# A change to a kernel

A Trainium2 kernel in raw Bass. Each change is traced through the code before it is run; then its result is given, and at the end why.

## The kernel

This version passes the check below. Parts that the changes do not touch are left out, as marked.

~~~python
from contextlib import ExitStack, contextmanager
import concourse.bass as bass
from concourse import mybir
ALU = mybir.AluOpType
ACT = mybir.ActivationFunctionType
AX = mybir.AxisListType.X
F32 = mybir.dt.float32
F32R = mybir.dt.float32r
I32 = mybir.dt.int32
U32 = mybir.dt.uint32
ds = bass.ds
P = 128
EPS = 1e-5
TOP = 2
DMA = 16
# ... lines 16 to 21 left out
class Steps:
    def __init__(self, eng, sem):
        self.eng, self.sem, self.n, self.base = eng, sem, 0, 0
    def mark(self, ins):
        ins.then_inc(self.sem, 1)
        self.n += 1
    def wait(self, apart=None):
        if apart:
            apart(self.eng, self.sem, self.base + self.n)
        else:
            self.eng.wait_ge(self.sem, self.base + self.n)
    @contextmanager
    def loop(self, trips, per):
        before = self.n
        with self.eng.Fori(0, trips) as i:
            self.base = i * per
            yield i
        assert self.n - before == per, f"{self.n - before} steps in the body, not {per}"
        self.base, self.n = 0, before + trips * per
def build_program(nc, x, ctx, Wq, bq, Wk, bk, router_w, gate_w, up_w, down_w, in_w, conv_w, conv_b,
                  xp_w, dtp_w, dtp_b, A_log, D_skip, gate2_w, w1, b1, w2, b2, out):
    B, L, DM = x.shape
    C = ctx.shape[2]
    CK = C // P
    T = L // P
    NT = B * T
    K = DM // P
    E, _, F = gate_w.shape
    FH = F // 2
    NS = A_log.shape[1]
    DI = in_w.shape[0]
    DC = DI // P
    R = dtp_w.shape[1]
    TAPS = conv_w.shape[2]
    XD = R + 2 * NS
    E2, _, FF = w1.shape
# ... lines 58 to 65 left out
    x1_dram = dram("x1_spill", [NT, P, DM])
# ... lines 67 to 71 left out
    top = ExitStack()
    with top:
        def sem(name):
            return top.enter_context(nc.semaphore(name))
        def sb(stack, name, shape, dt=F32):
            return stack.enter_context(nc.sbuf_tensor(name, shape, dt))
        PS = [top.enter_context(nc.psum_tensor(f"bank{i}", [P, 512], F32)) for i in range(8)]
        ident = sb(top, "ident", [P, P])
        ones = sb(top, "ones", [P, P])
        gate2T = sb(top, "gate2T", [P, K, E2])
        minus_half = sb(top, "minus_half", [P, T])
# ... lines 83 to 87 left out
        iota_e = sb(top, "iota_e", [P, E])
        logits = sb(top, "logits", [P, NT, E2])
        rwf = sb(top, "rwf", [P, TOP, NT])
        lidx = sb(top, "lidx", [P, 8], U32)
        a = ExitStack()
        DT = sb(a, "DT", [P, B, DC, L])
        DTU = sb(a, "DTU", [P, B, DC, L])
        ctxT = sb(a, "ctxT", [P, CK, B * L])
        U = sb(a, "U", [P, DC, L])
        wqkT = sb(a, "wqkT", [P, 2, CK, P])
        routerW = sb(a, "routerW", [P, K, E])
# ... lines 99 to 106 stand in the diff
        SC = sb(a, "SC", [P, NT, E])
        rwt = sb(a, "rwt", [P, TOP, NT])
        pos = sb(a, "pos", [P, TOP, NT], I32)
        slot_tok = sb(a, "slot_tok", [P, SLOT_TILES], I32)
# ... lines 111 to 153 stand in the diff
        I8 = sb(r, "I8", [P, NT, 8], U32)
        IF = sb(r, "IF", [P, TOP, NT])
        OH = sb(r, "OH", [P, TOP, NT, E])
        MM = sb(r, "MM", [P, NT, E])
        PX = sb(r, "PX", [P, NT + 1, E])
        PO = sb(r, "PO", [P, NT, E])
        PSEL = sb(r, "PSEL", [P, TOP, NT, E])
        posf = sb(r, "posf", [P, TOP, NT])
        cnt = sb(r, "cnt", [P, E])
        cnti = sb(r, "cnti", [P, E], I32)
        tiles = sb(r, "tiles", [P, E])
        incl = sb(r, "incl", [P, E])
        off = sb(r, "off", [P, E])
        iota_j = sb(r, "iota_j", [P, SLOT_TILES])
        cmpj = sb(r, "cmpj", [P, SLOT_TILES, E])
# ... lines 169 to 174 left out
        r.close()
        f = ExitStack()
        WGU = [sb(f, f"WGU{i}", [P, K, 2, F]) for i in range(2)]
        WD = [sb(f, f"WD{i}", [FH, 2, DM]) for i in range(2)]
        XG = [sb(f, f"XG{i}", [P, DM]) for i in range(2)]
        XGT = [sb(f, f"XGT{i}", [P, K, P]) for i in range(2)]
# ... lines 181 to 203 left out
        loh = sb(g, "loh", [P, TOP, E2])
        ltmp = sb(g, "ltmp", [P, TOP, NT, E2])
        lme = sb(g, "lme", [P, NT])
        lden = sb(g, "lden", [P, NT])
        g.close()
        a.close()
        h = ExitStack()
        W1R = sb(h, "W1R", [P, TOP, K, FF])
        W2R = sb(h, "W2R", [P, TOP, FT, DM])
        W1H = [sb(h, f"W1H{i}", [P, K, P], F32R) for i in range(2)]
        W1L = [sb(h, f"W1L{i}", [P, K, P], F32R) for i in range(2)]
        W2H = [sb(h, f"W2H{i}", [P, DM], F32R) for i in range(2)]
        W2L = [sb(h, f"W2L{i}", [P, DM], F32R) for i in range(2)]
        XS = sb(h, "XS", [P, K, L])
        XSH = sb(h, "XSH", [P, K, L], F32R)
        XSL = sb(h, "XSL", [P, K, L], F32R)
# ... lines 220 to 222 left out
        O = sb(h, "O", [P, T, DM])
        b1n = sb(h, "b1n", [FT, TOP, P])
        b1T = sb(h, "b1T", [P, TOP, FT])
        b2b = sb(h, "b2b", [P, TOP, DM])
        h.close()
        nat_loaded = sem("nat_loaded")
        ctx_loaded = sem("ctx_loaded")
# ... lines 230 to 236 stand in the diff
        set_c = sem("set_c")
# ... lines 238 to 250 stand in the diff
        ln_ready = sem("ln_ready")
        dt_ready = sem("dt_ready")
        xb_loaded = sem("xb_loaded")
        var_ready = sem("var_ready")
        rstd_ready = sem("rstd_ready")
        xn_ready = sem("xn_ready")
        qk_ready = sem("qk_ready")
        qk_copied = sem("qk_copied")
        t_ready = sem("t_ready")
        t_copied = sem("t_copied")
# ... lines 261 to 265 left out
        x1_ready = sem("x1_ready")
        x1_stored = sem("x1_stored")
        xn1_ready = sem("xn1_ready")
        xn1_stored = sem("xn1_stored")
        score_ready = sem("score_ready")
        score_copied = sem("score_copied")
# ... lines 272 to 354 left out
        def wait_apart(eng, sem_, value):
            if not isinstance(value, int):
                reg = wait_regs.setdefault(eng.engine, None) or eng.alloc_register(f"wait_value_{len(wait_regs)}")
                wait_regs[eng.engine] = reg
                eng.reg_mov(reg, value)
                eng.wait_ge(const_ready, 2)
                value = reg
            eng.wait_ge(sem_, value)
        def bank(i, parts, cols):
            return PS[i][0:parts, 0:cols]
        setup = [
            ([nat_qk[:, w, k * P:(k + 1) * P] for w in range(2) for k in range(CK)], P,
             P, wqkT[:].rearrange("p w k c -> p (w k c)")),
            *[([nat_in[:, c, k * P:(k + 1) * P] for c in range(DC)], P, P, inT[:, k, :]) for k in range(CK)],
            ([nat_xp[:, c * P:(c + 1) * P] for c in range(DC)], XD, P, xpT[:].rearrange("p c x -> p (c x)")),
            ([nat_dtp[:, c, :] for c in range(DC)], P, R, dtpT[:]),
            ([nat_g2[:, k * P:(k + 1) * P] for k in range(K)], E2, P, gate2T[:].rearrange("p k e -> p (k e)")),
            *[([nat_ctx[:, b * T + t, k * P:(k + 1) * P] for t in range(T)], P, P,
# ... lines 373 to 377 left out
        def _(sp):
            with nc.allow_non_contiguous_dma(reason="a few hundred words of weights"):
                sp.dma_start(nat_qk[:, 0, :], Wq).then_inc(nat_loaded, DMA)
                sp.dma_start(nat_qk[:, 1, :], Wk).then_inc(nat_loaded, DMA)
                sp.dma_start(nat_in[:], in_w.rearrange("(c p) k -> p c k", p=P)).then_inc(nat_loaded, DMA)
                sp.dma_start(nat_ctx[:], ctx.rearrange("b (t p) c -> p (b t) c", p=P)).then_inc(ctx_loaded, DMA)
                sp.dma_start(nat_xp[:], xp_w).then_inc(nat_loaded, DMA)
                sp.dma_start(nat_dtp[:], dtp_w.rearrange("(c p) r -> p c r", p=P)).then_inc(nat_loaded, DMA)
                sp.dma_start(nat_g2[:], gate2_w).then_inc(nat_loaded, DMA)
                sp.dma_start(nat_A[:], A_log.rearrange("(c p) n -> p c n", p=P)).then_inc(nat_loaded, DMA)
                sp.dma_start(convW[:], conv_w.rearrange("(c p) o t -> p c (o t)", p=P)).then_inc(nat_loaded, DMA)
                sp.dma_start(convB[:], conv_b.rearrange("(c p) -> p c", p=P)).then_inc(nat_loaded, DMA)
                sp.dma_start(dtB[:], dtp_b.rearrange("(c p) -> p c", p=P)).then_inc(nat_loaded, DMA)
                sp.dma_start(skip[:], D_skip.rearrange("(c p) -> p c", p=P)).then_inc(nat_loaded, DMA)
                sp.dma_start(qkb[:, 0:1], bq.rearrange("(p o) -> p o", o=1)).then_inc(nat_loaded, DMA)
                sp.dma_start(qkb[:, 1:2], bk.rearrange("(p o) -> p o", o=1)).then_inc(nat_loaded, DMA)
# ... lines 394 to 414 stand in the diff
                sp.wait_ge(hc_ready, b * NS + (n + 1))
                sp.dma_start(Cb[n % BC_RING][:], bc_dram[ds(b, 1), NS + n, :].to_broadcast([P, L])).then_inc(cb_loaded[n % BC_RING], DMA)
            def load_u(b):
                sp.dma_start(U[:].rearrange("p c l -> p (c l)"),
                             u_dram[ds(b, 1)].rearrange("b p f -> (b p) f")).then_inc(ul_loaded, DMA)
            def load_expert(j0, n):
                j = j0 + n
                e = sp.value_load(tile_exp[0:1, ds(j, 1)], min_val=0, max_val=E - 1)
                sp.wait_ge(up_ready, j + 1)
                w = WGU[n % 2]
                sp.dma_start(w[:, :, 0, :], gate_w[ds(e, 1)].rearrange("e (p k) f -> (e p) k f", p=P)).then_inc(gu_loaded[n % 2], DMA)
# ... lines 426 to 433 stand in the diff
                if n == NS // 2:
                    sp.wait_ge(slots_set, TOP * NT * DMA)
                    sp.dma_start(slotf[:], slot_dram.rearrange("(j p) o -> j (p o)", p=P)).then_inc(slots_loaded, DMA)
            sp.wait_ge(tex_ready, 1)
            sp.wait_ge(slots_ready, 1)
            with sp.Fori(1, B) as b:
# ... lines 440 to 445 left out
            def load_x1(b):
                sp.dma_start(X1[:], x1_dram[ds(b * T, T)].rearrange("t p d -> p t d")).then_inc(x1_loaded, DMA)
# ... lines 448 to 458 left out
            sp.sem_inc(x3_stored, DMA)
            sp.sem_inc(xt3_stored, DMA)
# ... lines 461 to 472 left out
            for k in range(TOP):
                sp.dma_start(b1n[:, k, :], b1[ds(ev[k], 1)].rearrange("e (c p) -> (e c) p", p=P)).then_inc(b1_loaded, DMA)
                sp.dma_start(b2b[:, k, :], b2[ds(ev[k], 1), :].to_broadcast([P, DM])).then_inc(b1_loaded, DMA)
# ... lines 476 to 496 left out
        def _(pool):
            step = Steps(pool, pool_step)
            pool.memset(zslots[:], 0.0).then_inc(const_ready, 1)
            step.mark(pool.memset(ident[:], 0.0))
            step.mark(pool.memset(ones[:], 1.0))
            step.wait()
            pool.affine_select(out=ident[:], in_=ident[:], compare_op=ALU.not_equal, fill=1.0, base=0,
                               pattern=[[-1, P]], channel_multiplier=1).then_inc(const_ready, 1)
            pool.memset(minus_half[:], -0.5).then_inc(const_ready, 1)
            pool.iota(iota_e[:], pattern=[[1, E]], base=0, channel_multiplier=0,
                      allow_small_or_imprecise_dtypes=True).then_inc(const_ready, 1)
            pool.memset(XP[:], 0.0).then_inc(const_ready, 1)
# ... lines 509 to 520 stand in the diff
                      allow_small_or_imprecise_dtypes=True).then_inc(const_ready, 1)
            pool.iota(tokid[:], pattern=[[P, NT]], base=0, channel_multiplier=1,
                      allow_small_or_imprecise_dtypes=True).then_inc(const_ready, 1)
            pool.wait_ge(const_ready, 8)
            pool.wait_ge(slots_zeroed, DMA)
# ... lines 526 to 530 left out
            pool.sem_inc(dbu_ready, BC_RING)
            def dbu(b, n):
# ... lines 533 to 538 left out
                pool.tensor_tensor(S[n % S_RING][:], DTU[:, ds(b, 1), :, :].rearrange("p b c l -> p (b c) l"),
                                   Bb[n % BC_RING][:].rearrange("p (o l) -> p o l", o=1).to_broadcast([P, DC, L]),
                                   ALU.mult).then_inc(dbu_ready, 1)
# ... lines 542 to 549 left out
            pool.wait_ge(dt_ready, B)
# ... lines 551 to 576 left out
            def rstd_and_gate(b):
                pool.wait_ge(var2_ready, b + 1)
                pool.tensor_tensor(rstd[:], vare[:], minus_half[:], ALU.pow).then_inc(rstd2_ready, 1)
                for c in range(DC):
                    wait_apart(pool, zt_ready, b * DC + (c + 1))
                    pool.tensor_tensor(ZT[:, c, :], ZT[:, c, :], DTU[:, ds(b, 1), c, :].rearrange("p b l -> p (b l)"),
                                       ALU.mult).then_inc(gate_ready, 1)
# ... lines 584 to 603 left out
            with pool.Fori(0, B - 2) as b:
# ... lines 605 to 608 left out
            with pool.Fori(0, B) as tb:
                with pool.Fori(0, TOP) as e:
                    it = pool.snap(tb * (TOP * FT) + e * FT)
                    for f in range(FT):
                        pool.wait_ge(w1h_ready, it + (f + 1))
                        pool.tensor_tensor(W1L[f % 2][:],
                                           W1R[:, ds(e, 1), :, f * P:(f + 1) * P].rearrange("p e k f -> p (e k) f"),
                                           W1H[f % 2][:].bitcast(F32), ALU.subtract).then_inc(w1l_ready, 1)
                        pool.wait_ge(w2h_ready, it + (f + 1))
                        pool.tensor_tensor(W2L[f % 2][:], W2R[:, ds(e, 1), f, :].rearrange("p e d -> p (e d)"),
# ... lines 619 to 668 stand in the diff
                u = b * NS + n
                wait_apart(act, scan_done, u + 1)
                for c in range(DC):
                    ins = act.activation(
                        dA[n % A_RING][:, c, 1:], DT[:, ds(b, 1), c, 1:].rearrange("p b l -> p (b l)"),
                        ACT.Exp, scale=negA[:, c, n:n + 1])
                ins.then_inc(da_ready, 1)
            def copy_xg(j0, n):
                j = j0 + n
                act.wait_ge(xgt_ready, j + 3)
                act.copy(XGT[n % 2][:], PS[4][:].rearrange("p (k t) -> p k t", k=K)).then_inc(xgt_copied, 1)
            def tanh_g(j0, n):
                act.wait_ge(up_ready, j0 + (n + 3))
                act.activation(TG[n % 2][:], PS[5][:, 0:F], ACT.Tanh, scale=0.5).then_inc(tg_ready, 1)
            def copy_ht(j0, n):
                act.wait_ge(ht_ready, j0 + (n + 1))
                act.copy(HT[n % 2][:], PS[6][0:FH, 0:2 * P].rearrange("p (k t) -> p k t", k=2)).then_inc(ht_copied, 1)
            def copy_y(j0, n):
# ... lines 687 to 689 left out
                act.copy(YT[n % 2][:], PS[7][:]).then_inc(yt_ready, 1)
# ... lines 691 to 694 left out
            act.wait_ge(dt_ready, B)
# ... lines 696 to 699 left out
            act.sem_inc(yt_ready, 1)
            act.sem_inc(yt_stored, DMA)
# ... lines 702 to 727 left out
            def silu_z(b):
                for c in range(DC):
                    act.wait_ge(zn_ready, b * DC + (c + 1))
                    act.activation(ZT[:, c, :], ZN[:, c, :], ACT.Silu).then_inc(zt_ready, 1)
            def combine_act(b, ahead):
# ... lines 733 to 735 left out
                for t in range(T):
                    act.wait_ge(t3_ready, b * T + (T + t + 1))
                    act.copy(XT3[:, :, t * P:(t + 1) * P],
                             PS[4 + t % 2][:].rearrange("p (k c) -> p k c", k=K)).then_inc(t3_copied, 1)
                wait_apart(act, lg_ready, b + 1)
                act.copy(logits[:, ds(b * T, T), :],
                         PS[6][:, 0:T * E2].rearrange("p (t e) -> p t e", t=T)).then_inc(lg_copied, 1)
# ... lines 743 to 747 left out
            act.activation(lsel[:], lsel[:], ACT.Exp).then_inc(lexp_ready, 1)
            act.wait_ge(b1_t, 1)
            act.copy(b1T[:], PS[6][:, 0:TOP * FT].rearrange("p (k f) -> p k f", k=TOP)).then_inc(b1_ready, 1)
            act.wait_ge(b1_ready, 1)
            with act.Fori(0, B) as tb:
                with act.Fori(0, TOP) as e:
                    it = act.snap(tb * (TOP * FT) + e * FT)
                    def split(f):
# ... lines 756 to 758 left out
                        act.copy(W1H[f % 2][:], W1R[:, ds(e, 1), :, f * P:(f + 1) * P].rearrange(
                            "p e k f -> p (e k) f")).then_inc(w1h_ready, 1)
                        act.wait_ge(down2_done, it + (f + 1))
                        act.copy(W2H[f % 2][:], W2R[:, ds(e, 1), f, :].rearrange("p e d -> p (e d)")
                                 ).then_inc(w2h_ready, 1)
                    def gelu(f):
                        wait_apart(act, up2_ready, it + (f + 3))
                        act.activation(HF[f % 2][:], PS[4 + f % 2][:], ACT.Gelu_apprx_tanh,
                                       bias=b1T[:, ds(e, 1), f:f + 1].rearrange("p e f -> p (e f)")).then_inc(hf_ready, 1)
                    split(0)
                    for f in range(FT):
                        if f + 1 < FT:
                            split(f + 1)
                        gelu(f)
        @block.vector
# ... lines 774 to 814 stand in the diff
                step.mark(ins)
                step.wait(apart=wait_apart)
                for t in range(T):
                    ins = dve.bn_aggr(mv[:, t, :], stats[:, t, :])
                step.mark(ins)
                step.wait()
                dve.tensor_scalar(vare[:].rearrange("p (t o) -> p t o", o=1), mv[:, :, 1:2], EPS, None,
                                  ALU.add).then_inc(ready, 1)
                dve.wait_ge(got, count)
                for t in range(T):
# ... lines 825 to 833 stand in the diff
                    step.wait()
                    dve.tensor_scalar(nneg[:, t:t + 1], nmax[:, t:t + 1], -1.0, None, ALU.mult).then_inc(nneg_ready, 1)
                def normalize(t):
                    dve.wait_ge(exp_ready, b * T + (t + 1))
                    step.mark(dve.reciprocal(rinv[:, t:t + 1], rsum[:, t:t + 1]))
                    step.wait()
                    dve.tensor_scalar(PR[:, t, :], PR[:, t, :], rinv[:, t:t + 1], None, ALU.mult).then_inc(p_ready, 1)
                row_max(0)
                row_max(1)
                for t in range(T):
# ... lines 844 to 864 stand in the diff
            for t in range(NT):
                ins = dve.max_index(I8[:, t, :], M8[:, t, :], SC[:, t, :])
            dve.tensor_tensor(diff[:].rearrange("p (t o) -> p t o", o=1), M8[:, :, 1:2], M8[:, :, 0:1],
                              ALU.subtract).then_inc(diff_ready, 1)
# ... lines 869 to 872 left out
            dve.wait_ge(const_ready, 4)
            for k in range(TOP):
                ins = dve.tensor_tensor(OH[:, k], iota_e[:].rearrange("p (o e) -> p o e", o=1).to_broadcast([P, NT, E]),
                                        IF[:, k, :].rearrange("p (t o) -> p t o", o=1).to_broadcast([P, NT, E]),
                                        ALU.is_equal)
            do(ins)
            dve.tensor_tensor(MM[:], OH[:, 0], OH[:, 1], ALU.add).then_inc(mask_ready, 1)
            dve.wait_ge(ex_ready, 1)
            do(dve.tensor_scalar(den[:], ex[:], 1.0, None, ALU.add))
            do(dve.reciprocal(rwt[:, 0, :], den[:]))
            do(dve.tensor_tensor(rwt[:, 1, :], ex[:], rwt[:, 0, :], ALU.mult))
            dve.wait_ge(rank_ready, 1)
            do(dve.memset(PX[:, 0, :], 0.0))
            totals = PS[5][:, 0:NT * E].rearrange("p (t e) -> p t e", t=NT)
            for t in range(NT):
                do(dve.tensor_tensor(PX[:, t + 1, :], PX[:, t, :], totals[:, t, :], ALU.add))
            do(dve.tensor_tensor(PO[:], PX[:, 0:NT, :], PS[4][:, 0:NT * E].rearrange("p (t e) -> p t e", t=NT), ALU.add))
            do(dve.tensor_scalar(cnt[:], PX[:, NT, :], (P - 1) / 2, 1 / P, ALU.add, ALU.mult))
# ... lines 891 to 903 left out
            dve.wait_ge(const_ready, 8)
# ... lines 905 to 913 left out
            dve.sem_inc(hc_ready, BC_RING)
            dve.sem_inc(added, GROUP - 1)
            def scan(b, n):
# ... lines 917 to 921 left out
                dve.tensor_tensor_scan(flat, dA[n % A_RING][:].rearrange("p c l -> p (c l)"), flat, 0.0,
                                       ALU.mult, ALU.add).then_inc(scan_done, 1)
                dve.wait_ge(cb_loaded[n % BC_RING], b * (NS // BC_RING * DMA) + (n // BC_RING + 1) * DMA)
                dve.wait_ge(scan_done, u + (A_RING + 1))
                dve.tensor_tensor(s_[:], s_[:], Cb[n % BC_RING][:].rearrange("p (o l) -> p o l", o=1).to_broadcast([P, DC, L]),
                                  ALU.mult).then_inc(hc_ready, 1)
                if n % GROUP:
# ... lines 929 to 931 left out
                    dve.tensor_tensor(s_[:], s_[:], S[n % S_RING - 1][:], ALU.add).then_inc(added, 1)
            def take_y(b):
                dve.wait_ge(s_summed, b * (NS // GROUP) + (NS // GROUP + 1))
                dve.wait_ge(ul_loaded, b * DMA + DMA)
                for c in range(DC):
                    dve.scalar_tensor_tensor(DTU[:, ds(b, 1), c, :].rearrange("p b l -> p (b l)"), U[:, c, :],
                                             skip[:, c:c + 1], PS[c][:], ALU.mult, ALU.add).then_inc(y_ready, 1)
            def silu_h(j0, n):
                dve.wait_ge(tg_ready, j0 + (n + 1))
                dve.scalar_tensor_tensor(GG[n % 2][:], TG[n % 2][:], 1.0, PS[5][:, 0:F], ALU.add,
                                         ALU.mult).then_inc(gg_ready, 1)
                dve.wait_ge(gg_ready, j0 + (n + 1))
                dve.scalar_tensor_tensor(HH[n % 2][:], GG[n % 2][:], 0.5, PS[5][:, F:2 * F], ALU.mult,
                                         ALU.mult).then_inc(hh_ready, 1)
# ... lines 946 to 968 left out
            def statistics(src, norm, ready):
# ... lines 970 to 973 left out
                step.wait(apart=wait_apart)
# ... lines 975 to 977 left out
                step.wait()
                dve.tensor_scalar(vare[:].rearrange("p (t o) -> p t o", o=1), mv[:, :, 1:2], EPS, None,
                                  ALU.add).then_inc(ready, 1)
            def normalized(dst, src, norm, got, count, done):
                _, mv, _, rstd = norm
                dve.wait_ge(got, count)
                for t in range(T):
                    dve.tensor_scalar(dst[:, t, :], src[:, t, :], mv[:, t, 0:1], rstd[:, t:t + 1],
                                      ALU.subtract, ALU.mult).then_inc(done, 1)
            def add_first(b):
                dve.wait_ge(x1_loaded, b * DMA + DMA)
                dve.wait_ge(y_loaded[0], b * (T * DMA) + T * DMA)
                for t in range(T):
                    dve.scalar_tensor_tensor(X1[:, t, :], Y1[:, t, :], rwt[:, 0, ds(b * T + t, 1)], X1[:, t, :],
                                             ALU.mult, ALU.add).then_inc(part_ready, 1)
            def add_second(b):
                dve.wait_ge(y_loaded[1], b * (T * DMA) + T * DMA)
                for t in range(T):
                    dve.wait_ge(part_ready, b * T + (t + 1))
                    dve.scalar_tensor_tensor(X2[:, t, :], Y2[:, t, :], rwt[:, 1, ds(b * T + t, 1)], X1[:, t, :],
                                             ALU.mult, ALU.add).then_inc(x2_ready, 1)
                dve.wait_ge(x2_ready, b * T + T)
                statistics(X2, norm, var2_ready)
            def combine(b, ahead):
                dve.wait_ge(x3_stored, b * DMA + DMA)
                for t in range(T):
                    dve.wait_ge(gt_ready, b * T + (t + 1))
                    dve.tensor_tensor(X3[:, t, :], PS[t][:], X2[:, t, :], ALU.add).then_inc(x3_ready, 1)
# ... lines 1006 to 1040 left out
            dve.tensor_tensor(lsel[:], lsel[:], lme[:].rearrange("p (o t) -> p o t", o=1).to_broadcast([P, TOP, NT]),
                              ALU.subtract).then_inc(lme_ready, 1)
# ... lines 1043 to 1045 left out
            dve.tensor_tensor(rwf[:], lsel[:], lme[:].rearrange("p (o t) -> p o t", o=1).to_broadcast([P, TOP, NT]),
                              ALU.mult).then_inc(rwf_ready, 1)
            dve.sem_inc(y2_added, 1)
            with dve.Fori(0, B) as tb:
# ... lines 1050 to 1053 left out
                dve.tensor_tensor(XSL[:], XS[:], XSH[:].bitcast(F32), ALU.subtract).then_inc(xs_split, 1)
                with dve.Fori(0, TOP) as e:
                    it = dve.snap(tb * (TOP * FT) + e * FT)
                    for f in range(FT):
# ... lines 1058 to 1060 left out
                        dve.tensor_tensor(HFL[f % 2][:], HF[f % 2][:], HFH[f % 2][:].bitcast(F32),
                                          ALU.subtract).then_inc(hfl_ready, 1)
                    dve.wait_ge(o_loaded, tb * DMA + DMA)
                    dve.wait_ge(b1_loaded, 2 * TOP * DMA)
                    for t in range(T):
                        w = rwf[:, ds(e, 1), ds(tb * T + t, 1)].rearrange("p e t -> p (e t)")
                        dve.scalar_tensor_tensor(O[:, t, :], b2b[:, ds(e, 1), :].rearrange("p e d -> p (e d)"), w,
                                                 O[:, t, :], ALU.mult, ALU.add).then_inc(ob_ready, 1)
                    dve.wait_ge(down2_done, it + (FT + 2))
                    for t in range(T):
                        w = rwf[:, ds(e, 1), ds(tb * T + t, 1)].rearrange("p e t -> p (e t)")
                        dve.wait_ge(ob_ready, tb * (TOP * T) + e * T + (t + 1))
                        ins = dve.scalar_tensor_tensor(O[:, t, :], PS[t][:], w, O[:, t, :], ALU.mult, ALU.add)
# ... lines 1074 to 1076 left out
        def _(pe):
            pe.wait_ge(nat_loaded, NAT_LOADS * DMA)
            pe.wait_ge(const_ready, 2)
            for i, (srcs, parts_in, parts, dst) in enumerate(setup):
                if i >= 2:
                    pe.wait_ge(set_c, i - 1)
                if i == len(setup) - 2 * B:
                    pe.wait_ge(ctx_loaded, DMA)
                w = dst.shape[1] // len(srcs)
                for k, src in enumerate(srcs):
# ... lines 1087 to 1129 stand in the diff
                    four_transposes(PR[:, t, :], t, t_ready)
                pe.wait_ge(t_copied, b * 12 + 2 * T)
                for t in range(T):
                    if t >= 2:
                        pe.wait_ge(x1_ready, b * T + (t - 1))
                    for k in range(K):
# ... lines 1136 to 1152 stand in the diff
            pe.matmul(PS[5][:, 0:NT * E], ones[:], MM[:].rearrange("p t e -> p (t e)"), start=True,
                      stop=True).then_inc(rank_ready, 1)
            pe.sem_inc(s_summed, 1)
            pe.sem_inc(xgt_ready, 2)
            pe.sem_inc(up_ready, 2)
            pe.sem_inc(down_ready, 2)
# ... lines 1159 to 1165 left out
            def turn_x(j0, n):
                xg = XG[n % 2][:].rearrange("p (q k) -> p k q", k=K)
# ... lines 1168 to 1170 left out
                for k in range(K):
                    ins = pe.transpose(PS[4][:, k * P:(k + 1) * P], xg[:, k, :], ident[:])
                ins.then_inc(xgt_ready, 1)
            def up(j0, n):
                pe.wait_ge(xgt_copied, j0 + (n + 1))
                pe.wait_ge(gu_loaded[n % 2], block_of(j0, 2 * DMA) + (n // 2 + 1) * 2 * DMA)
                for k in range(K):
                    ins = pe.matmul(PS[5][:, 0:2 * F], XGT[n % 2][:, k, :],
                                    WGU[n % 2][:, k].rearrange("p g f -> p (g f)"), start=(k == 0), stop=(k == K - 1))
# ... lines 1180 to 1247 left out
            pe.sem_inc(t3_ready, T)
# ... lines 1249 to 1260 left out
            pe.sem_inc(up2_ready, 2)
            pe.sem_inc(down2_done, 2)
# ... lines 1263 to 1307 left out
~~~

## The check

Each version is built for the chip and then run in the instruction-level simulator with its race detector on. The run must end, and the outputs must be finite and agree with the reference within bounds. A version can fail by a data race, a semaphore race, a deadlock, NaN or inf, wrong values, a read of memory that it has not written, or a refusal by the build. The simulator fills memory that was never written with NaN and refuses most reads of bytes that still belong to an earlier tile.

## Change 1, to the kernel above

~~~diff
--- before.py
+++ after.py
@@ -99,8 +99,6 @@
         qkb = sb(a, "qkb", [P, 2])
         convW = sb(a, "convW", [P, DC, TAPS])
         convB = sb(a, "convB", [P, DC])
-        halfW = sb(a, "halfW", [P, DC, TAPS])
-        halfB = sb(a, "halfB", [P, DC])
         dtB = sb(a, "dtB", [P, DC])
         skip = sb(a, "skip", [P, DC])
         negA = sb(a, "negA", [P, DC, NS])
@@ -111,43 +109,45 @@
         tile_exp = sb(a, "tile_exp", [P, SLOT_TILES], I32)
         pcol = [sb(a, f"pcol{k}", [P, T], I32) for k in range(TOP)]
         s = ExitStack()
-        nat_qk = sb(s, "nat_qk", [P, 2, C])
-        nat_in = sb(s, "nat_in", [P, DC, C])
-        nat_xp = sb(s, "nat_xp", [XD, DI])
-        nat_dtp = sb(s, "nat_dtp", [P, DC, R])
-        nat_g2 = sb(s, "nat_g2", [E2, DM])
-        nat_A = sb(s, "nat_A", [P, DC, NS])
-        nat_ctx = sb(s, "nat_ctx", [P, NT, C])
         zslots = sb(s, "zslots", [SLOT_TILES, P])
         XP = sb(s, "XP", [P, DC, L + TAPS - 1])
         XH = sb(s, "XH", [P, DC, L])
-        TH = sb(s, "TH", [P, DC, L])
         ZZ = sb(s, "ZZ", [P, DC, L])
-        WW = sb(s, "WW", [P, DC, L])
         ND = sb(s, "ND", [P, DC, L])
         RL = sb(s, "RL", [P, DC, L])
         xdb = sb(s, "xdb", [XD, L])
         inT = sb(s, "inT", [P, CK, DI])
         xpT = sb(s, "xpT", [P, DC, XD])
         dtpT = sb(s, "dtpT", [R, DI])
+        w = ExitStack()
+        nat_qk = sb(w, "nat_qk", [P, 2, C])
+        nat_in = sb(w, "nat_in", [P, DC, C])
+        nat_xp = sb(w, "nat_xp", [XD, DI])
+        nat_dtp = sb(w, "nat_dtp", [P, DC, R])
+        nat_g2 = sb(w, "nat_g2", [E2, DM])
+        nat_A = sb(w, "nat_A", [P, DC, NS])
+        nat_ctx = sb(w, "nat_ctx", [P, NT, C])
+        w.close()
+        q = ExitStack()
+        QKT = sb(q, "QKT", [P, 2, L])
+        XNT = sb(q, "XNT", [P, K, L])
+        ATT = sb(q, "ATT", [P, K, L])
+        PR = sb(q, "PR", [P, T, L])
+        X1A = sb(q, "X1A", [P, T, DM])
+        XN1 = sb(q, "XN1", [P, T, DM])
+        XN = sb(q, "XN", [P, T, DM])
+        XB = sb(q, "XB", [P, T, DM])
+        nmax = sb(q, "nmax", [P, T])
+        nneg = sb(q, "nneg", [P, T])
+        rsum = sb(q, "rsum", [P, T])
+        rinv = sb(q, "rinv", [P, T])
+        q.close()
         s.close()
         m = ExitStack()
         dA = [sb(m, f"dA{i}", [P, DC, L]) for i in range(A_RING)]
         S = [sb(m, f"S{i}", [P, DC, L]) for i in range(S_RING)]
         Bb = [sb(m, f"Bb{i}", [P, L]) for i in range(BC_RING)]
         Cb = [sb(m, f"Cb{i}", [P, L]) for i in range(BC_RING)]
-        q = ExitStack()
-        XB = sb(q, "XB", [P, T, DM])
-        XN = sb(q, "XN", [P, T, DM])
-        XNT = sb(q, "XNT", [P, K, L])
-        ATT = sb(q, "ATT", [P, K, L])
-        PR = sb(q, "PR", [P, T, L])
-        QKT = sb(q, "QKT", [P, 2, L])
-        nmax = sb(q, "nmax", [P, T])
-        nneg = sb(q, "nneg", [P, T])
-        rsum = sb(q, "rsum", [P, T])
-        rinv = sb(q, "rinv", [P, T])
-        q.close()
         r = ExitStack()
         tri = sb(r, "tri", [P, P])
         M8 = sb(r, "M8", [P, NT, 8])
@@ -230,7 +230,6 @@
         slots_zeroed = sem("slots_zeroed")
         const_ready = sem("const_ready")
         pool_step = sem("pool_step")
-        act_step = sem("act_step")
         dve_step = sem("dve_step")
         small_ready = sem("small_ready")
         set_t = sem("set_t")
@@ -238,13 +237,13 @@
         xin_ready = sem("xin_ready")
         xp_ready = sem("xp_ready")
         xh_ready = sem("xh_ready")
-        th_ready = sem("th_ready")
         u_ready = sem("u_ready")
         u_spilled = sem("u_spilled")
         xd_ready = sem("xd_ready")
         xd_copied = sem("xd_copied")
         bc_stored = sem("bc_stored")
         dtp_ready = sem("dtp_ready")
+        abs_ready = sem("abs_ready")
         z_ready = sem("z_ready")
         r_ready = sem("r_ready")
         w_ready = sem("w_ready")
@@ -394,21 +393,27 @@
                 sp.dma_start(routerW[:], router_w.rearrange("(k p) e -> p k e", p=P)).then_inc(nat_loaded, DMA)
                 sp.wait_ge(const_ready, 1)
                 sp.dma_start(slot_dram.rearrange("(j p) o -> j (p o)", p=P), zslots[:]).then_inc(slots_zeroed, DMA)
-            with sp.Fori(0, B) as b:
+            def load_x(b):
+                sp.dma_start(XB[:], x[ds(b, 1)].rearrange("b (t p) d -> p (b t) d", p=P)).then_inc(xb_loaded, DMA)
+            def sequence_transfers(b, last):
                 sp.wait_ge(u_ready, b + 1)
                 sp.dma_start(u_dram[ds(b, 1)].rearrange("b p f -> (b p) f"),
                              U[:].rearrange("p c l -> p (c l)")).then_inc(u_spilled, DMA)
+                sp.wait_ge(x1_ready, (b + 1) * T)
+                if not last:
+                    load_x(b + 1)
+                sp.dma_start(x1_dram[ds(b * T, T)].rearrange("t p d -> p t d"), X1A[:]).then_inc(x1_stored, DMA)
                 sp.wait_ge(xd_copied, b + 1)
                 sp.dma_start(bc_dram[ds(b, 1)].rearrange("b n l -> (b n) l"), xdb[R:XD, :]).then_inc(bc_stored, DMA)
-            with sp.Fori(0, B) as b:
-                sp.wait_ge(dt_ready, B)
-                sp.dma_start(XB[:], x[ds(b, 1)].rearrange("b (t p) d -> p (b t) d", p=P)).then_inc(xb_loaded, DMA)
-                sp.wait_ge(x1_ready, (b + 1) * T)
-                sp.dma_start(x1_dram[ds(b * T, T)].rearrange("t p d -> p t d"), XB[:]).then_inc(x1_stored, DMA)
                 sp.wait_ge(xn1_ready, b + 1)
                 sp.dma_start(xn_dram[ds(b * L, L), :].rearrange("(t p) d -> p t d", p=P),
-                             XN[:]).then_inc(xn1_stored, DMA)
-                wait_apart(sp, x1_stored, b * DMA + DMA)
+                             XN1[:]).then_inc(xn1_stored, DMA)
+            load_x(0)
+            for stored in (u_spilled, bc_stored, x1_stored, xn1_stored):
+                sp.sem_inc(stored, DMA)
+            with sp.Fori(0, B - 1) as b:
+                sequence_transfers(b, False)
+            sequence_transfers(B - 1, True)
             def load_bc(b, n):
                 sp.wait_ge(dbu_ready, b * NS + (n + 1))
                 sp.dma_start(Bb[n % BC_RING][:], bc_dram[ds(b, 1), n, :].to_broadcast([P, L])).then_inc(bb_loaded[n % BC_RING], DMA)
@@ -426,8 +431,12 @@
                 sp.dma_start(w[:, :, 1, :], up_w[ds(e, 1)].rearrange("e (p k) f -> (e p) k f", p=P)).then_inc(gu_loaded[n % 2], DMA)
                 sp.wait_ge(down_ready, j + 1)
                 sp.dma_start(WD[n % 2][:], down_w[ds(e, 1)].rearrange("e (p k) d -> (e p) k d", p=FH)).then_inc(wd_loaded[n % 2], DMA)
-            sp.wait_ge(bc_stored, B * DMA)
-            sp.wait_ge(u_spilled, B * DMA)
+            sp.wait_ge(bc_stored, B * DMA + DMA)
+            sp.wait_ge(u_spilled, B * DMA + DMA)
+            sp.wait_ge(x1_stored, B * DMA + DMA)
+            sp.wait_ge(xn1_stored, B * DMA + DMA)
+            sp.wait_ge(dt_ready, B)
+            sp.wait_ge(score_copied, B)
             load_u(0)
             for n in range(NS):
                 load_bc(0, n)
@@ -509,12 +518,16 @@
             def rstd_of(count, ready, done):
                 pool.wait_ge(ready, count)
                 pool.tensor_tensor(rstd[:], vare[:], minus_half[:], ALU.pow).then_inc(done, 1)
-            with pool.Fori(0, B) as b:
-                rstd_of(b * 2 + 1, var_ready, rstd_ready)
+            rstd_of(1, var_ready, rstd_ready)
+            with pool.Fori(0, B - 1) as b:
                 rstd_of(b * 2 + 2, var_ready, rstd_ready)
+                rstd_of(b * 2 + 3, var_ready, rstd_ready)
+            rstd_of(2 * B, var_ready, rstd_ready)
             pool.wait_ge(score_copied, B)
-            pool.wait_ge(x1_stored, B * DMA)
-            pool.wait_ge(xn1_stored, B * DMA)
+            pool.wait_ge(x1_stored, B * DMA + DMA)
+            pool.wait_ge(xn1_stored, B * DMA + DMA)
+            pool.wait_ge(bc_stored, B * DMA + DMA)
+            pool.wait_ge(dt_ready, B)
             pool.affine_select(out=tri[:], in_=ones[:], compare_op=ALU.is_gt, fill=0.0, base=0,
                                pattern=[[1, P]], channel_multiplier=-1).then_inc(const_ready, 1)
             pool.iota(iota_j[:], pattern=[[1, SLOT_TILES]], base=0, channel_multiplier=0,
@@ -619,50 +632,57 @@
                                            W2H[f % 2][:].bitcast(F32), ALU.subtract).then_inc(w2l_ready, 1)
         @block.scalar
         def _(act):
-            step = Steps(act, act_step)
             act.wait_ge(nat_loaded, NAT_LOADS * DMA)
-            step.mark(act.activation(negA[:], nat_A[:], ACT.Exp))
-            step.wait()
+            act.activation(negA[:], nat_A[:], ACT.Exp).then_inc(small_ready, 1)
+            act.wait_ge(small_ready, 1)
             act.mul(negA[:], negA[:], -1.0).then_inc(small_ready, 1)
             for i, (_, _, parts, dst) in enumerate(setup):
                 act.wait_ge(set_t, i + 1)
                 act.copy(dst, bank(4 + i % 2, parts, dst.shape[1])).then_inc(set_c, 1)
-            act.wait_ge(const_ready, 5)
-            with act.Fori(0, B) as b:
+            def copy_xin(b):
                 for c in range(DC):
                     act.wait_ge(xin_ready, b * DC + (c + 1))
                     act.copy(XP[:, c, TAPS - 1:], PS[c][:]).then_inc(xp_ready, 1)
-                act.wait_ge(xh_ready, b + 1)
-                act.activation(TH[:], XH[:], ACT.Tanh).then_inc(th_ready, 1)
-                act.wait_ge(xd_ready, b + 1)
-                act.copy(xdb[:], PS[4][0:XD, :]).then_inc(xd_copied, 1)
-                first = step.n
-                for c in range(DC):
-                    act.wait_ge(r_ready, b * DC + (c + 1))
-                    act.activation(ZZ[:, c, :], PS[c][:], ACT.Abs, bias=dtB[:, c:c + 1]).then_inc(act_step, 1)
-                act.wait_ge(act_step, b * DC + (first + DC))
-                act.activation(ZZ[:], ZZ[:], ACT.Exp, scale=-1.0).then_inc(z_ready, 1)
-                act.wait_ge(w_ready, b * 2 + 2)
-                act.activation(TH[:], WW[:], ACT.Ln).then_inc(ln_ready, 1)
-                act.wait_ge(bc_stored, b * DMA + DMA)
-            step.n += B * DC
             def copy_t(count, dst, i):
                 act.wait_ge(t_ready, count)
                 act.copy(dst, PS[4 + i % 2][:].rearrange("p (k c) -> p k c", k=K)).then_inc(t_copied, 1)
-            with act.Fori(0, B) as b:
+            def sequence_act(b, last):
                 act.wait_ge(qk_ready, b + 1)
                 for w in range(2):
                     act.activation(QKT[:, w, :], PS[6 + w][:], ACT.Identity, bias=qkb[:, w:w + 1]).then_inc(qk_copied, 1)
                 for t in range(T):
-                    copy_t(b * 12 + (t + 1), XNT[:, :, t * P:(t + 1) * P], t)
-                for t in range(T):
                     act.wait_ge(nneg_ready, b * T + (t + 1))
                     act.activation(PR[:, t, :], PS[6 + t % 2][:], ACT.Exp, bias=nneg[:, t:t + 1],
                                    accum_out=rsum[:, t:t + 1]).then_inc(exp_ready, 1)
                 for t in range(T):
+                    copy_t(b * 12 + (t + 1), XNT[:, :, t * P:(t + 1) * P], t)
+                for t in range(T):
                     copy_t(b * 12 + (T + t + 1), ATT[:, :, t * P:(t + 1) * P], t)
+                act.wait_ge(xh_ready, b + 1)
+                act.wait_ge(u_spilled, b * DMA + DMA)
+                act.activation(U[:], XH[:], ACT.Silu).then_inc(u_ready, 1)
+                act.wait_ge(xd_ready, b + 1)
+                act.wait_ge(bc_stored, b * DMA + DMA)
+                act.copy(xdb[:], PS[0][0:XD, :]).then_inc(xd_copied, 1)
                 for t in range(T):
                     copy_t(b * 12 + (2 * T + t + 1), XNT[:, :, t * P:(t + 1) * P], t)
+                for c in range(DC):
+                    act.wait_ge(r_ready, b * DC + (c + 1))
+                    act.activation(ZZ[:, c, :], PS[c][:], ACT.Abs, bias=dtB[:, c:c + 1]).then_inc(abs_ready, 1)
+                act.wait_ge(abs_ready, b * DC + DC)
+                act.activation(ZZ[:], ZZ[:], ACT.Exp, scale=-1.0).then_inc(z_ready, 1)
+                wait_apart(act, score_ready, b + 1)
+                act.copy(SC[:, ds(b * T, T), :], PS[6][:, 0:T * E].rearrange("p (t e) -> p t e", t=T)
+                         ).then_inc(score_copied, 1)
+                if not last:
+                    copy_xin(b + 1)
+                act.wait_ge(w_ready, b * 2 + 2)
+                act.activation(ZZ[:], XH[:], ACT.Ln).then_inc(ln_ready, 1)
+            act.wait_ge(const_ready, 5)
+            copy_xin(0)
+            with act.Fori(0, B - 1) as b:
+                sequence_act(b, False)
+            sequence_act(B - 1, True)
             act.wait_ge(diff_ready, 1)
             act.activation(ex[:], diff[:], ACT.Exp).then_inc(ex_ready, 1)
             def decay(b, n):
@@ -774,41 +794,6 @@
         def _(dve):
             step = Steps(dve, dve_step)
             dve.wait_ge(nat_loaded, NAT_LOADS * DMA)
-            dve.tensor_scalar(halfW[:], convW[:], 0.5, None, ALU.mult).then_inc(small_ready, 1)
-            dve.tensor_scalar(halfB[:], convB[:], 0.5, None, ALU.mult).then_inc(small_ready, 1)
-            dve.wait_ge(small_ready, 3)
-            with step.loop(B, 3 * DC + 2) as b:
-                for c in range(DC):
-                    dve.wait_ge(xp_ready, b * DC + (c + 1))
-                    step.mark(dve.tensor_scalar(XH[:, c, :], XP[:, c, TAPS - 1:], halfW[:, c, TAPS - 1:TAPS],
-                                                halfB[:, c:c + 1], ALU.mult, ALU.add))
-                for j in range(TAPS - 1):
-                    for c in range(DC):
-                        if c == 0:
-                            step.wait()
-                        ins = dve.scalar_tensor_tensor(XH[:, c, :], XP[:, c, j:j + L], halfW[:, c, j:j + 1],
-                                                       XH[:, c, :], ALU.mult, ALU.add)
-                        if j < TAPS - 2:
-                            step.mark(ins)
-                ins.then_inc(xh_ready, 1)
-                dve.wait_ge(th_ready, b + 1)
-                dve.scalar_tensor_tensor(U[:], TH[:], 1.0, XH[:], ALU.add, ALU.mult).then_inc(u_ready, 1)
-                for c in range(DC):
-                    dve.wait_ge(dtp_ready, b * DC + (c + 1))
-                    dve.tensor_scalar(RL[:, c, :], PS[c][:], dtB[:, c:c + 1], 0.0, ALU.add, ALU.max).then_inc(r_ready, 1)
-                dve.wait_ge(z_ready, b + 1)
-                dve.tensor_scalar(WW[:], ZZ[:], 1.0, None, ALU.add).then_inc(w_ready, 1)
-                dve.wait_ge(w_ready, b * 2 + 1)
-                dve.scalar_tensor_tensor(ND[:], WW[:], 1.0, ZZ[:], ALU.subtract, ALU.subtract).then_inc(w_ready, 1)
-                dve.wait_ge(w_ready, b * 2 + 2)
-                step.mark(dve.tensor_tensor(RL[:], RL[:], ND[:], ALU.subtract))
-                dve.wait_ge(ln_ready, b + 1)
-                step.wait()
-                step.mark(dve.tensor_tensor(DT[:, ds(b, 1)].rearrange("p b c l -> p (b c) l"), RL[:], TH[:], ALU.add))
-                step.wait()
-                (dve.tensor_tensor(DTU[:, ds(b, 1)].rearrange("p b c l -> p (b c) l"),
-                                            DT[:, ds(b, 1)].rearrange("p b c l -> p (b c) l"), U[:], ALU.mult)).then_inc(dt_ready, 1)
-                dve.wait_ge(u_spilled, b * DMA + DMA)
             def layernorm(src, dst, count, ready, got, done):
                 for t in range(T):
                     ins = dve.bn_stats(stats[:, t, :], src[:, t, :])
@@ -825,9 +810,10 @@
                     ins = dve.tensor_scalar(dst[:, t, :], src[:, t, :], mv[:, t, 0:1], rstd[:, t:t + 1],
                                             ALU.subtract, ALU.mult)
                 ins.then_inc(done, 1)
-            with step.loop(B, 4 + 2 * T) as b:
+            def layernorm_x(b):
                 dve.wait_ge(xb_loaded, b * DMA + DMA)
                 layernorm(XB, XN, b * 2 + 1, var_ready, rstd_ready, xn_ready)
+            def softmax(b):
                 def row_max(t):
                     dve.wait_ge(e_ready, b * T + (t + 1))
                     step.mark(dve.tensor_reduce(nmax[:, t:t + 1], PS[6 + t % 2][:], AX, ALU.max))
@@ -844,21 +830,63 @@
                     normalize(t)
                     if t + 2 < T:
                         row_max(t + 2)
+            def convolve(b):
+                for c in range(DC):
+                    dve.wait_ge(xp_ready, b * DC + (c + 1))
+                    step.mark(dve.tensor_scalar(XH[:, c, :], XP[:, c, TAPS - 1:], convW[:, c, TAPS - 1:TAPS],
+                                                convB[:, c:c + 1], ALU.mult, ALU.add))
+                for j in range(TAPS - 1):
+                    for c in range(DC):
+                        if c == 0:
+                            step.wait()
+                        ins = dve.scalar_tensor_tensor(XH[:, c, :], XP[:, c, j:j + L], convW[:, c, j:j + 1],
+                                                       XH[:, c, :], ALU.mult, ALU.add)
+                        if j < TAPS - 2:
+                            step.mark(ins)
+                ins.then_inc(xh_ready, 1)
+            def positive_part(b):
+                for c in range(DC):
+                    dve.wait_ge(dtp_ready, b * DC + (c + 1))
+                    dve.tensor_scalar(RL[:, c, :], PS[c][:], dtB[:, c:c + 1], 0.0, ALU.add, ALU.max).then_inc(r_ready, 1)
+            def softplus(b):
+                dt, dtu = (a_[:, ds(b, 1)].rearrange("p b c l -> p (b c) l") for a_ in (DT, DTU))
+                dve.wait_ge(z_ready, b + 1)
+                dve.tensor_scalar(XH[:], ZZ[:], 1.0, None, ALU.add).then_inc(w_ready, 1)
+                dve.wait_ge(w_ready, b * 2 + 1)
+                dve.scalar_tensor_tensor(ND[:], XH[:], 1.0, ZZ[:], ALU.subtract, ALU.subtract).then_inc(w_ready, 1)
+                dve.wait_ge(w_ready, b * 2 + 2)
+                step.mark(dve.tensor_tensor(RL[:], RL[:], ND[:], ALU.subtract))
+                dve.wait_ge(ln_ready, b + 1)
+                step.wait()
+                step.mark(dve.tensor_tensor(dt, RL[:], ZZ[:], ALU.add))
+                step.wait()
+                dve.tensor_tensor(dtu, dt, U[:], ALU.mult).then_inc(dt_ready, 1)
+            def sequence_dve(b, last):
+                softmax(b)
+                convolve(b)
+                dve.wait_ge(x1_stored, b * DMA + DMA)
                 for t in range(T):
                     dve.wait_ge(o_ready, b * T + (t + 1))
-                    dve.tensor_tensor(XB[:, t, :], PS[6 + t % 2][:], XB[:, t, :], ALU.add).then_inc(x1_ready, 1)
+                    dve.tensor_tensor(X1A[:, t, :], PS[6 + t % 2][:], XB[:, t, :], ALU.add).then_inc(x1_ready, 1)
                 dve.wait_ge(x1_ready, b * T + T)
-                layernorm(XB, XN, b * 2 + 2, var_ready, rstd_ready, xn1_ready)
-                dve.wait_ge(score_ready, b + 1)
-                dve.tensor_copy(SC[:, ds(b * T, T), :], PS[6][:, 0:T * E].rearrange("p (t e) -> p t e", t=T)
-                                ).then_inc(score_copied, 1)
                 dve.wait_ge(xn1_stored, b * DMA + DMA)
+                layernorm(X1A, XN1, b * 2 + 2, var_ready, rstd_ready, xn1_ready)
+                positive_part(b)
+                if not last:
+                    layernorm_x(b + 1)
+                softplus(b)
+            layernorm_x(0)
+            with step.loop(B - 1, 3 * DC + 2 + 4 + 2 * T) as b:
+                sequence_dve(b, False)
+            sequence_dve(B - 1, True)
             def do(ins):
                 step.mark(ins)
                 step.wait()
             dve.wait_ge(score_copied, B)
-            dve.wait_ge(x1_stored, B * DMA)
-            dve.wait_ge(xn1_stored, B * DMA)
+            dve.wait_ge(x1_stored, B * DMA + DMA)
+            dve.wait_ge(xn1_stored, B * DMA + DMA)
+            dve.wait_ge(bc_stored, B * DMA + DMA)
+            dve.wait_ge(slots_zeroed, DMA)
             for t in range(NT):
                 ins = dve.max(M8[:, t, :], SC[:, t, :])
             do(ins)
@@ -1087,43 +1115,33 @@
                     ins = pe.transpose(PS[4 + i % 2][0:parts, k * w:(k + 1) * w], src, ident[0:parts_in, 0:parts_in])
                 ins.then_inc(set_t, 1)
             pe.wait_ge(set_c, len(setup))
-            with pe.Fori(0, B) as b:
+            def in_proj(b):
                 for c in range(DC):
                     for k in range(CK):
                         ins = pe.matmul(PS[c][:], inT[:, k, c * P:(c + 1) * P], ctxT[:, k, ds(b * L, L)],
                                         start=(k == 0), stop=(k == CK - 1))
                     ins.then_inc(xin_ready, 1)
-                pe.wait_ge(u_ready, b + 1)
-                for c in range(DC):
-                    ins = pe.matmul(PS[4][0:XD, :], xpT[:, c, :], U[:, c, :], start=(c == 0), stop=(c == DC - 1))
-                ins.then_inc(xd_ready, 1)
-                pe.wait_ge(xd_copied, b + 1)
-                for c in range(DC):
-                    pe.matmul(PS[c][:], dtpT[:, c * P:(c + 1) * P], xdb[0:R, :],
-                              start=True, stop=True).then_inc(dtp_ready, 1)
-                pe.wait_ge(z_ready, b + 1)
-                pe.wait_ge(r_ready, b * DC + DC)
             def four_transposes(src, i, count):
                 for k in range(K):
                     ins = pe.transpose(PS[4 + i % 2][:, k * P:(k + 1) * P], src[:, k * P:(k + 1) * P], ident[:])
                 ins.then_inc(count, 1)
-            with pe.Fori(0, B) as b:
+            def sequence_pe(b, last):
                 for w in range(2):
                     for k in range(CK):
                         ins = pe.matmul(PS[6 + w][:], wqkT[:, w, k, :], ctxT[:, k, ds(b * L, L)],
                                         start=(k == 0), stop=(k == CK - 1))
                 ins.then_inc(qk_ready, 1)
-                pe.wait_ge(xn_ready, b + 1)
-                for t in range(T):
-                    if t >= 2:
-                        pe.wait_ge(t_copied, b * 12 + (t - 1))
-                    four_transposes(XN[:, t, :], t, t_ready)
                 pe.wait_ge(qk_copied, b * 2 + 2)
                 for t in range(T):
                     if t >= 2:
                         pe.wait_ge(exp_ready, b * T + (t - 1))
                     pe.matmul(PS[6 + t % 2][:], QKT[:, 0, t * P:(t + 1) * P], QKT[:, 1, :],
                               start=True, stop=True).then_inc(e_ready, 1)
+                pe.wait_ge(xn_ready, b + 1)
+                for t in range(T):
+                    if t >= 2:
+                        pe.wait_ge(t_copied, b * 12 + (t - 1))
+                    four_transposes(XN[:, t, :], t, t_ready)
                 for t in range(T):
                     pe.wait_ge(p_ready, b * T + (t + 1))
                     pe.wait_ge(t_copied, b * 12 + (T + t - 1))
@@ -1136,17 +1154,32 @@
                         ins = pe.matmul(PS[6 + t % 2][:], XNT[:, k, t * P:(t + 1) * P], ATT[:, k, :],
                                         start=(k == 0), stop=(k == K - 1))
                     ins.then_inc(o_ready, 1)
+                pe.wait_ge(u_ready, b + 1)
+                for c in range(DC):
+                    ins = pe.matmul(PS[0][0:XD, :], xpT[:, c, :], U[:, c, :], start=(c == 0), stop=(c == DC - 1))
+                ins.then_inc(xd_ready, 1)
+                pe.wait_ge(xd_copied, b + 1)
+                for c in range(DC):
+                    pe.matmul(PS[c][:], dtpT[:, c * P:(c + 1) * P], xdb[0:R, :],
+                              start=True, stop=True).then_inc(dtp_ready, 1)
                 pe.wait_ge(xn1_ready, b + 1)
                 for t in range(T):
                     pe.wait_ge(t_copied, b * 12 + (2 * T + t - 1))
-                    four_transposes(XN[:, t, :], t, t_ready)
+                    four_transposes(XN1[:, t, :], t, t_ready)
                 pe.wait_ge(t_copied, b * 12 + 3 * T)
                 for t in range(T):
                     for k in range(K):
                         ins = pe.matmul(PS[6][:, t * E:(t + 1) * E], XNT[:, k, t * P:(t + 1) * P], routerW[:, k, :],
                                         start=(k == 0), stop=(k == K - 1))
                 ins.then_inc(score_ready, 1)
+                pe.wait_ge(abs_ready, b * DC + DC)
+                if not last:
+                    in_proj(b + 1)
                 pe.wait_ge(score_copied, b + 1)
+            in_proj(0)
+            with pe.Fori(0, B - 1) as b:
+                sequence_pe(b, False)
+            sequence_pe(B - 1, True)
             pe.wait_ge(mask_ready, 1)
             pe.wait_ge(const_ready, 6)
             pe.matmul(PS[4][:, 0:NT * E], tri[:], MM[:].rearrange("p t e -> p (t e)"), start=True, stop=True)
~~~

### Trace

1. The hunks in order.
 - Allocation: halfW, halfB, TH, WW go. nat_* move to stack `w`, closed, then `q` (QKT, XNT, ATT, PR, X1A, XN1, XN, XB, four small ones) reuses those bytes inside `s`; `m` and `r` later reuse `s`.
 - Semaphores: act_step and th_ready go, abs_ready comes.
 - SP: load_x, sequence_transfers, four `sem_inc(stored, DMA)`, more waits before load_u.
 - Pool: rstd order, more waits before `tri`.
 - ACT: merged sequence_act, Silu, xdb from PS[0], Ln into ZZ, SC copy.
 - DVE: convolve with convW, softplus using XH as scratch, X1A/XN1, merged loop.
 - PE: in_proj one sequence ahead, xd in PS[0], energies before the XN transposes.

2. Shapes. copy_t views a 512-word bank as K by P, so K=4, DM=512. The `b * 12` counts with 3T copies give T=4, L=512. wqkT's 2·CK·128 columns in one bank, and `len(setup) - 2 * B`, give CK=2. The old PS[4] beside PS[c] gives DC at most 4; 3·DC marks mean TAPS=4.

3. Does `q` overwrite a nat_* buffer still in use? With DC=4, nat_* take about 2+4+2+2 KiB plus under 1 KiB plus 4·B KiB for nat_ctx. QKT (4), XNT, ATT, PR (8 each) fill 0–28 KiB, X1A and XN1 28–44, XN 44–52, XB 52–60. Only XB (SP's `load_x(0)`) and XN (layernorm_x(0)) are written before setup ends. They need nat_* to pass 44 KiB, so B above 8; DT and DTU alone would then take over 128 KiB beside 32 for ctxT and 110 for `s` and `q`. QKT waits for qk_ready, which PE gives after `set_c, len(setup)`. nat_A is read before ACT's own `small_ready, 1` wait. Closed.

4. Does the space fit? B is not printed. For B=4, DC=4, per partition: DT and DTU 65,536; ctxT 16,384; U 8,192; wqkT 2,048; other `a` and top buffers about 4,000. In `s`: zslots 512, XP 8,240, XH/ZZ/ND/RL 32,768, xdb 2,048, inT 4,096, dtpT 2,048, xpT about 1,000. `q`: 4,096 + 7·8,192 = 61,440, plus about 64. Sum about 208,400 bytes; the Trainium skill's figure of about 208 KiB usable is 212,992. It fits by some 4.6 KB at B=4, and easily at smaller B. The exact value rests on unprinted dimensions; a modest risk remains.

5. Do the DVE counts match? convolve marks DC + 2·DC = 12, softmax 2T = 8, layernorm(X1A) 2, softplus 2, layernorm_x(b+1) 2. Total 26, and `3 * DC + 2 + 4 + 2 * T` is 12+2+4+8 = 26. The two marks of layernorm_x(0) stay in `n` while base is i·26. The last call stands outside the loop with base 0. Matches.

6. rstd counts: DVE asks 1, then in trip b 2b+2 and 2b+3, last 2B. Pool serves 1, (2b+2, 2b+3), 2B. Could Pool overwrite rstd while layernorm(X1A) still reads it? The next vare write follows bn_stats and bn_aggr, each awaited through dve_step, on the strict FIFO DVE, so the earlier reads have ended.

7. Stored semaphores. `sem_inc` gives 16. At b=0 `u_spilled ≥ 16` passes; at b=1 it needs 32, sequence 0's spill; the last wait is 16B+16. Could two DMAs on one semaphore be in flight? Spill b follows u_ready, behind ACT's wait for spill b−1. bc_stored is fenced by ACT likewise, x1_stored and xn1_stored by DVE. xb_loaded's load b+1 follows x1_ready (b+1)·T, after load b was consumed. No ambiguous increments.

8. Deadlock, trip b=0. PE: in_proj(0), qk; ACT: copy_xin(0), QKT, the exps; energies 2 and 3 wait exp_ready 1 and 2. The XN transposes then meet ACT's copies, placed after the exps. DVE finishes softmax, then convolve (xp_ready already given), then the X1A adds. o(2) waits x1_ready 1. ACT Silu gives u_ready; PE's xd matmul follows o(3); xd_copied releases dtp. DVE: layernorm(X1A), positive_part, layernorm_x(1), whose load SP issued at x1_ready. ACT: XN1 copies, Abs, Exp, then score_ready. PE reaches score after `t_copied ... 3 * T`, then abs_ready, in_proj(1), letting ACT's copy_xin(1) go on to Ln. DVE waits ln_ready; nobody waits backward. The last trip skips in_proj, copy_xin and load on every engine. No cycle.

9. PSUM. PS[0] for xd: xin was copied (xp_ready), DVE convolved it, ACT gave u_ready. PS[c] for dtp waits xd_copied; DVE reads, then r_ready, then ACT Abs, then abs_ready b·4+4 before in_proj(b+1). PS[6]: score_copied precedes the next qk; PS[7]'s last o is read before xn1_ready. PS[4]/[5]: `t_copied` b·12+3 and so on leave each bank copied; the end of a trip reached 3T. No collision.

10. SBUF reuse in trips.
 - XH: softplus overwrites it after z_ready, which ACT issues after Silu; convolve(b+1) comes after ln_ready.
 - ZZ: Ln overwrites it after w_ready 2b+2, both readers done; Abs(b+1) waits r_ready, behind DVE's dt add.
 - U: Silu(b+1) waits xh_ready, issued by DVE after dtu; PE's reader ended before dtp.
 - XP: copy_xin(b+1) follows xh_ready.
 - XN: layernorm_x(b+1) follows o_ready, so PE's transposes are over.
 - X1A waits x1_stored; XN1 waits xn1_stored and o_ready.
 - XNT: the XN1 copy follows o; the next XN copy follows score_ready.

11. Reuse of `s` by `m` and `r`. `tri` and M8 lie after the dA, S, Bb, Cb rings. Pool waits score_copied, both X stores, bc_stored and dt_ready. DVE waits the stores and slots_zeroed, and its last dt add, whose inputs are RL and ZZ, was awaited. ACT's dA comes after diff_ready, carrying DVE's waits, so zslots and xdb are read out. SP waits all four stores, dt_ready and score_copied before Bb, Cb and U. Pool writes `tri` before its slots_zeroed wait, but zslots is at the base of `s`, under dA[0]. Closed.

12. small_ready now totals 2, not 3; the printed waiter wants 1. Whether a left-out line wants 3 is not printed. negA's reader, decay, follows the mul through set_c, PE and qk_ready. Arithmetic: XH is the full convolution, Silu equals the former (tanh+1)·half form; softplus is RL − ND + ln(1+z) as before. Silu is already used by silu_z. PS and SBUF operands are legal for ACT and DVE.

13. No fault was found. The riskiest new access is XB's early load over the former nat_* stack; QKT to XN being allocated first keeps it clear. The small residue is the space sum and left-out lines. Forecast: it passes.

Verdict before the run: it passes the check (chance of passing: 79 in 100).

### Result

The version failed with a data race.

~~~text
RaceCondition: Single-core race (core 0)
READ(minus_half) without proper synchronization with prior op WRITE(minus_half) which is Pool instruction #10, but this READ is only synchronized with Pool instructions through #7.
Prior Instruction I-1025 :  PL Memset out=[dt.float32@minus_half_set:[[4, 128], [1, 4]]] mode=Const constant=3204448256  update:S[const_ready]++1
Current Instruction I-1029 :  PL TensorTensor wait:S[var_ready]>=1 out=[dt.float32@rstd_set:[[4, 128], [1, 4]]] in=[dt.float32@vare_set:[[4, 128], [1, 4]], dt.float32@minus_half_set:[[4, 128], [1, 4]]] op=AluOpType.pow  update:S[rstd_ready]++1
~~~

## Trying a fix

Pool's pow for `rstd_of(1, var_ready, rstd_ready)` reads `minus_half`, written by Pool memset #10, while its waits cover Pool only through #7, the range of `step.wait()`. That memset gives the third `const_ready`; Pool never waits for it before the pow. The old first layernorm ran behind `dt_ready`, reached through ACT's `act.wait_ge(const_ready, 5)`, so `var_ready` carried the constants. The added `layernorm_x(0)` needs only `nat_loaded` and `xb_loaded`, so its `var_ready` carries nothing of them. A repair has to put a `const_ready` wait in front of the first pow. On Pool it covers every later pow; on DVE it would delay statistics that need no constant. Count 5 takes in all five `const_ready` increments issued by then. The other printed readers of Pool constants keep their waits.

~~~diff
--- before.py
+++ after.py
@@ -519,4 +519,5 @@
                 pool.wait_ge(ready, count)
                 pool.tensor_tensor(rstd[:], vare[:], minus_half[:], ALU.pow).then_inc(done, 1)
+            pool.wait_ge(const_ready, 5)
             rstd_of(1, var_ready, rstd_ready)
             with pool.Fori(0, B - 1) as b:
~~~

The five increments counted come from Pool instructions issued before the wait, and the sixth comes with `tri`, after it. The wait therefore cannot block, and it orders the write of `minus_half` before every pow. No count or space total changes. The remaining risk is a second fault behind this early one: the reuse of bytes by `q`, `m` and `r`, or a left-out reader that relied on the former order. The printed waits speak against one. Chance of passing: 85 in 100.

The patched version passed the check.

The run confirms that `pool.wait_ge(const_ready, 5)` removes the race and that the check finds no second fault behind it; it was not run on a chip. The patch cures the fault. Count 3 already covers `minus_half`, so 5 also holds the first pow behind the `iota_e` and `XP` writes. "carries nothing of them" is false for `zslots`: SP passes `sp.wait_ge(const_ready, 1)` before `load_x(0)`. "has to put a `const_ready` wait" is too narrow: the `minus_half` memset could also be issued before Pool's first `step.wait()` and marked with `step.mark`, so that this wait covers it, with the `const_ready` counts adjusted.

## Why change 1 failed

The deciding rule is that program order on Pool does not count as completion: a later Pool instruction that reads an earlier one's output needs a wait that covers the write, or an explicit drain between them. The check applies it to every such pair; the Trainium skill's GPSIMD page gives it for partitions that a different Q7 core wrote.

Before the change the cover ran through DVE's convolution, which waited for `xp_ready`, given by ACT behind its own constant wait.

Chip harm is unclear. Both operands cover 128 partitions from partition 0, so each Q7 core reads its own writes, while the stale reads measured on that page are across different cores.

The trace in hindsight. Step 6 is where the gap lies. It checked the `rstd_of` counts and asked "Could Pool overwrite rstd", but not what orders the other operand, `minus_half`, after its memset. Step 3 had already noted that XB and XN are written before setup ends, so the first statistics no longer follow the convolution. Step 8 showed that waits end, not that they carry the old orderings.

The printed code showed it. Walking back from `rstd_of(1, ...)` through `load_x(0)` ends at `const_ready` 1, and `minus_half` is increment 3.

Step 13's "No fault was found" falls with it. The marks total of 26 in step 5 stands on recount, and the patched version passed without a change to any allocation.

To carry over. When a change moves a phase ahead of another, list every constant its first instructions read, including ones the same Pool engine wrote, and trace a completion wait from each write to the read. A removed cross-engine wait may have been the only one.
